# A change to a kernel

A Trainium2 kernel in raw Bass for eight cores. Each change is traced through the code before it is run; then its result is given, and at the end why.

## The inputs

From the reference program:

~~~python
kernel_name = 'mk_recurrent_d2_jaxref_r8_0ba7a1'
~~~

The reference program's inputs, by name, type and shape, before any split over the cores:

~~~text
L0_attn_x: float32 [4, 256, 512]
L0_attn_wq: float32 [512, 512]
L0_attn_wk: float32 [512, 512]
L0_attn_wv: float32 [512, 512]
L0_attn_wo: float32 [512, 512]
L0_ffn_gate_w: float32 [8, 512]
L0_ffn_gate_b: float32 [8]
L0_ffn_expert_w: float32 [8, 512, 512]
L0_ffn_expert_b: float32 [8, 512]
L1_attn_w_qkv: float32 [768, 512]
L1_attn_b_qkv: float32 [768]
L1_attn_w_dense: float32 [512, 512]
L1_attn_b_dense: float32 [512]
L1_ffn_router_w: float32 [4, 512]
L1_ffn_A: float32 [4, 16, 512]
L1_ffn_B: float32 [4, 512, 16]
~~~

## The kernel

This version passes the check below. Parts that the changes do not touch are left out, as marked.

~~~python
from collections import namedtuple
from contextlib import ExitStack
import numpy as np
import concourse.bass as bass
from concourse import mybir
from concourse.alu_op_type import AluOpType as ALU
F32 = mybir.dt.float32
F16 = mybir.dt.float16
BF16 = mybir.dt.bfloat16
U32 = mybir.dt.uint32
ACT = mybir.ActivationFunctionType
AX = mybir.AxisListType
CORES = 8
BATCH, SEQ, C = 4, 256, 512
P = 128
TILES = SEQ // P
CH = C // P
QT = (TILES, 1)
HEADS, HD = 32, 16
KV_HEADS = 8
GROUP = 4
PAIRS = GROUP // 2
GROUPS = HEADS // GROUP
BLK = 64
MAXROW = 3 * HD
FLAG = MAXROW + 2
BIG = 32768.0
VW = 2 * HD + 1
EXPERTS = 8
# ... lines 30 to 39 left out
LATE = W_QKV0 // 512
UNITS = EXPERTS + 1
ROUTER_AT = EXPERTS
A_AT = EXPERTS + LORA
W_SMALL = A_AT + LORA * RANK
# ... lines 45 to 50 left out
def build(nc, a):
    ctx = ExitStack()
    with ctx:
# ... lines 54 to 57 left out
        w_all = sb("w_all", [P, EXPERTS, 2, CH, 512], F16)
# ... lines 59 to 71 left out
        identb = sb("identb", [P, P], BF16)
        ones = sb("ones", [P, P], F16)
        upper = sb("upper", [P, P], F16)
        mask_qk = sb("mask_qk", [P, P], BF16)
        mask_kq = sb("mask_kq", [P, P], BF16)
# ... lines 77 to 86 left out
        xT = sb("xT", [P, 2, CH, SEQ], F16)
        xT_at = nc.sbuf_base - 2 * CH * SEQ * 2
        xs = [[nc.alloc_sbuf_tensor_at(f"xs{i}{c}", [P, SEQ], F16, offset=xT_at + 2 * SEQ * (CH * i + c)) for c in range(CH)] for i in range(2)]
        x_nat = ffn[:].rearrange("p t n -> p (t n)").bitcast(F16).rearrange("p (i t n) -> p i t n", i=2, t=TILES)
        aT = [sb(f"aT{l}", [P, 2, CH, P * QT[l]], F16) for l in range(2)]
        qs = [sb(f"qs{l}", [P, QT[l], HEADS, BLK], F16) for l in range(2)]
        ks0, ks1 = sb("ks0", [P, TILES, HEADS, BLK], F16), sb("ks1", [P, TILES, KV_HEADS, 2, BLK], F16)
        ks = [ks0[:], ks1[:].rearrange("p t h r k -> p t (h r) k")]
        y_split = ks0[:].rearrange("p t h k -> p (t h k)")[:, 0:2 * TILES * C].rearrange("p (i t n) -> p i t n", i=2, t=TILES)
# ... lines 96 to 102 stand in the diff
        rot, cosx = p32, p32[:, W_QKV1:2 * W_QKV1]
        p_his = sb("p_his", [P, 2, 3 * 512], F16)
        p_hi = [p_his[:, i, :] for i in range(2)]
        x32T = p_his[:].rearrange("p i n -> p (i n)").bitcast(F32)[:, 0:CH * SEQ].rearrange("p (c n) -> p c n", c=CH)
        p_lo = sb("p_lo", [P, 3 * 512], F16)
        perm = p_lo[:, 0:TILES * SEQ].rearrange("p (t n) -> p t n", t=TILES)
        iota = p_lo[:, TILES * SEQ:(TILES + 1) * SEQ]
        permT = sb("permT", [P, TILES, SEQ], F16)
        recip = sb("recip", [P, TILES, GROUP])
        attn = [sb(f"attn{l}", [P, QT[l], P]) for l in range(2)]
        logits = [sb(f"logits{l}", [P, QT[l], 8]) for l in range(2)]
        top = [sb(f"top{l}", [P, QT[l], 8]) for l in range(2)]
        top_at = [sb(f"top_at{l}", [P, QT[l], 8], U32) for l in range(2)]
        top_f = [sb(f"top_f{l}", [P, QT[l], 2]) for l in range(2)]
        chosen = sb("chosen", [P, TILES, EXPERTS], F16)
        below = sb("below", [P, TILES, EXPERTS], F16)
        place = sb("place", [P, TILES, EXPERTS])
        slot_of = sb("slot_of", [P, TILES])
        early = sb("early", [P, EXPERTS])
        first = sb("first", [P, 1], mybir.dt.int32)
        twice = sb("twice", [P, EXPERTS])
        apart = sb("apart", [P, EXPERTS])
        mine = sb("mine", [P, UNITS])
        chosenT = sb("chosenT", [EXPERTS, SEQ], F16)
# ... lines 127 to 135 left out
        psBW = ps("psBW", [P, 4, 512])
        psB, psW = psBW[:, 0:3, :], psBW[:, 3, :]
        psS = ps("psS", [P, 2, 512])
        psT = ps("psT", [P, 512])
        psO = ps("psO", [P, 512])
        tT = psT[:, :].bitcast(F16)
        o_ps = psO[:, 0:TILES * GROUP * (HD + 1)].rearrange("p (t h v) -> p t h v", t=TILES, h=GROUP)
        both = """x_in xn bn mv var rstd xt_ps xt_hi xt_lo proj small rope v_hi v_lo qk_hi qk_again qk_lo cleared logits top top_at top_f
            attn at_ps at_hi at_lo out th gated weighed"""
        one = """const x_32 x_out w_hi w_lo ones made masks rot cosx swap flags
# ... lines 146 to 152 stand in the diff
        pieces, until = [], {}
        def block_of(e):
            return (e + LATE) % EXPERTS
        def weight(name, dst, src, at, width):
            step = SLOT // width
            for c in range(0, CH, step):
                pieces.append((dst[:, :, c:c + step, at:at + width], src[c // step]))
            until[name] = len(pieces)
        def small_weight(name, dst, src):
            pieces.append((dst, src))
            until[name] = len(pieces)
        for part in range(3):
            weight(f"qkv0_{part}", w_all[:, part], a["w_qkv0"][part], 0, 512)
# ... lines 166 to 168 left out
        for e in range(EXPERTS):
            weight(f"exp{e}", w_all[:, block_of(e)], a["w_exp"][e], 0, 512)
# ... lines 171 to 176 left out
        def piece(i):
            dst, src = pieces[i]
# ... lines 179 to 199 left out
        def stacked(l, part, lo, hi):
            src = heads(rot, lo, hi)
# ... lines 202 to 211 left out
        def score_banks(l):
            return 3 if l == 0 else 2
# ... lines 214 to 232 left out
        def banked(jobs, order):
            out, i = [], 0
            for x in jobs:
# ... lines 236 to 241 left out
                if x[0] == "gather":
                    out.append(((3, 5)[x[1]], *x))
                    continue
                out.append((order[i % len(order)], *x))
# ... lines 246 to 256 left out
        K_AT = PAIRS * SEQ
        def turned_queries(l):
            w = P * QT[l]
            return tT[:, 0:PAIRS * w].rearrange("p (j n) -> p j n", j=PAIRS)
        def turned_chunk(l):
            return psW[:, 0:P * TILES] if l == 0 else psT[:, K_AT // 2:K_AT // 2 + P * QT[l]]
# ... lines 263 to 269 stand in the diff
        def exact_place(x):
            at, w = (0, 3 * 512) if x.layer == 0 else (2 * 512 * (x.group % 2), 2 * 512)
            return p32[:, at:at + w]
        def high_place(x):
            if x.layer == 1 and x.group % 3 == 2:
                return kT[1][:].rearrange("p j r n -> p (j r n)")
            return p_hi[x.group % (2, 3)[x.layer]][:, 0:512 * score_banks(x.layer)]
        def last_in_high_place(x):
            return x.n - 1 if x.layer == 0 or x.group < 2 else x.n - 2
        def low_place(x):
            if x.layer == 0 and x.group % 2 == 1:
                return w_o1[:].rearrange("p i c n -> p (i c n)")[:, 0:3 * 512]
            if x.group % 2 == 0:
                return p_lo[:, 0:512 * score_banks(x.layer)]
            return kT[0][:].rearrange("p j r n -> p (j r n)")
        SHARED = (GROUPS - 1, TILES * GROUPS - 1)
        def low_share(x):
            w = 512 * score_banks(x.layer)
            return w if x.n not in SHARED else w // 2
        def last_low(x):
            return max(x.n - 1, 0) if x.layer == 0 else max(GROUPS, x.n - 1)
# ... lines 291 to 308 left out
        @block.gpsimd
        def _(pool):
            pool.memset(minus_half[:], -0.5).then_inc(s["masks"], 1)
            pool.memset(mask_qk[:], 0.0).then_inc(s["masks"], 1)
            pool.memset(mask_kq[:], 0.0).then_inc(s["masks"], 1)
            pool.wait_ge(s["masks"], 3)
            pool.affine_select(out=mask_qk[:], in_=mask_qk[:], compare_op=ALU.is_ge, fill=NEG, base=0,
                               pattern=[[-1, P]], channel_multiplier=1).then_inc(s["masks"], 1)
            pool.affine_select(out=mask_kq[:], in_=mask_kq[:], compare_op=ALU.is_ge, fill=NEG, base=0,
                               pattern=[[1, P]], channel_multiplier=-1).then_inc(s["masks"], 1)
            def clear(l):
                for t in range(TILES):
                    pool.memset(ks[l][:, t, :, MAXROW:FLAG], 1.0)
                    last = pool.memset(ks[l][:, t, :, FLAG + 1:BLK], 0.0)
                for t in range(QT[l]):
# ... lines 324 to 332 stand in the diff
            pool.wait_ge(s["upper"], 1)
            pool.affine_select(out=upper[:], in_=upper[:], compare_op=ALU.is_gt, fill=0.0, base=0,
                               pattern=[[1, P]], channel_multiplier=-1).then_inc(s["upper"], 1)
            def rms(l, lo, hi, count):
                pool.wait_ge(s[f"var{l}"], count)
                pool.tensor_tensor(rstd[:, lo:hi], var_eps[:, lo:hi], minus_half[:, lo:hi], ALU.pow).then_inc(s[f"rstd{l}"], 1)
            def job(_, kind, *at):
# ... lines 340 to 342 left out
                elif kind == "stack":
                    l, t, part = at
                    if l == 0:
                        m = number0(t, part)
                        lo, hi = 512 * m, 512 * (m + 1)
                    else:
                        m, lo, hi = PROJ1[t, part]
                    pool.wait_ge(s[f"qk_hi{l}"], m + 1)
                    dst, src, low = stacks(l, t, part), stacked(l, part, lo, hi), (2 if part == 1 else 1) * HD
                    pool.tensor_tensor(dst[..., low:low + HD], src, dst[..., 0:HD], ALU.subtract).then_inc(s[f"qk_lo{l}"], 1)
# ... lines 353 to 359 left out
            def run0(these):
                pool.wait_ge(s["gather"], 2)
# ... lines 362 to 368 stand in the diff
            for t in range(TILES):
                rms(0, t, t + 1, t + 1)
            clear(1)
            program(job, run0, run1)
        @block.scalar
        def _(act):
            so_far = Pieces()
            def split(up_to):
                for i in so_far.until(up_to):
                    act.wait_ge(*staged(i))
                    if i == until[f"exp{EXPERTS - LATE - 1}"]:
                        act.wait_ge(s["v_ps"], TILES)
                    dst, src = piece(i)
                    act.activation(dst[:, 0], src, ACT.Copy, scale=WS).then_inc(s["w_hi"], 1)
            def job(bank, kind, *at):
                ps = bank_of[bank]
                half = ps.bitcast(F16)
                if kind in ("weights", "high"):
                    split(*at)
                elif kind == "turn":
                    l, t = at
                    act.wait_ge(s[f"xt_ps{l}"], done(l, t))
                    if l == 0:
                        act.activation(x32T[:, :, t * P:(t + 1) * P], ps.rearrange("p (c n) -> p c n", c=CH),
                                       ACT.Copy, scale=XS * WS).then_inc(s["x_32"], 1)
                    act.activation(xT[:, 0, :, t * P:(t + 1) * P], ps.rearrange("p (c n) -> p c n", c=CH),
                                   ACT.Copy, scale=XS).then_inc(s[f"xt_hi{l}"], 1)
                elif kind == "proj":
                    l, t, part = at
                    if l == 0 and part < 2:
# ... lines 399 to 404 left out
                        act.activation(dst2[:, :, 1], src2[:, :, 0], ACT.Copy, scale=rope0[:, t, 2:3]).then_inc(s["rot"], 1)
                    elif l == 0:
                        act.wait_ge(s["v_ps"], t + 1)
                        act.activation(vs[0][:, t, :, 0:HD], heads(ps, 0, 512), ACT.Copy, scale=OUT).then_inc(s["v_hi0"], 1)
                    elif part == 1:
                        act.wait_ge(s["proj1"], PROJ1[t, part][0] + 1)
                        act.activation(vs[1][:, t, :, 0:HD], heads(ps, 128, 256), ACT.Copy, scale=OUT).then_inc(s["v_hi1"], 1)
                elif kind == "stack":
                    l, t, part = at
                    if l == 0:
                        m = number0(t, part)
                        lo, hi = 512 * m, 512 * (m + 1)
                    else:
                        m, lo, hi = PROJ1[t, part]
                    dst = stacks(l, t, part)
                    act.wait_ge(s[f"rope{l}"], m + 1)
                    act.activation(dst[..., 0:HD], stacked(l, part, lo, hi), ACT.Copy).then_inc(s[f"qk_hi{l}"], 1)
                    j = 1 if part == 1 else 2
                    act.activation(dst[..., j * HD:(j + 1) * HD], stacked(l, part, lo, hi), ACT.Copy).then_inc(s[f"qk_again{l}"], 1)
                elif kind == "natural":
                    act.wait_ge(s["xn0"], TILES)
                    act.activation(x_nat[:, 0], xn[:], ACT.Copy, scale=XS).then_inc(s["nat_hi"], 1)
                elif kind == "gather" and at[0] == 0:
                    act.wait_ge(s["gather"], 1)
                    for c in range(CH):
                        last = act.activation(xs[0][c][:], psBW[:, c // 2, SEQ * (c % 2):SEQ * (c % 2 + 1)], ACT.Copy)
                    last.then_inc(s["xs_hi"], 1)
                elif kind == "chosen":
                    act.wait_ge(s["chosen_T"], 1)
                    act.activation(permT[:], half[:, 0:TILES * SEQ].rearrange("p (t n) -> p t n", t=TILES), ACT.Copy, scale=XS * WS).then_inc(s["permT"], 1)
                    act.activation(chosenT[:], half[0:EXPERTS, TILES * SEQ:(TILES + 1) * SEQ], ACT.Copy, scale=XS).then_inc(s["chosenT"], 1)
                elif kind == "split_y":
                    t, = at
                    act.wait_ge(s["mixed"], UNITS - 1 + t)
                    act.activation(y_split[:, 0, t, :], ffn[:, t, :], ACT.Copy, scale=OUT).then_inc(s["y_hi"], 1)
# ... lines 440 to 446 left out
                elif kind == "queries" and at[0] == 0:
                    act.wait_ge(s["queries1"], 1)
                    act.activation(qT1[:, 0:GROUPS // 2, :, :], half.rearrange("p (g j n) -> p g j n", j=PAIRS, n=P),
# ... lines 450 to 458 stand in the diff
                elif kind == "delta":
                    act.wait_ge(s["delta"], 1)
                    act.activation(th[:, 1, :], ps, ACT.Tanh, scale=0.5 * OUT).then_inc(s["th1"], 1)
            def turned(x):
                act.wait_ge(s["t1"], x.n + 1)
                act.activation(qT[x.group % 2][:], turned_queries(x.layer), ACT.Copy).then_inc(s["q_t"], 1)
            def with_maxima(x):
                act.wait_ge(s["t2"], x.n + 1)
                act.activation(qmT[:, :, 0:P * QT[x.layer]], turned_queries(x.layer), ACT.Copy).then_inc(s["qm_t"], 1)
            def softmax(x, part):
                n, w = x.n, score_banks(x.layer)
                scale = HD ** -0.5 if x.layer == 0 else 1.0 / HD
                src = scores_place(x).rearrange("p a n -> p (a n)")
                if part == 0:
# ... lines 473 to 475 left out
                    act.activation(high_place(x), src, ACT.Exp, scale=scale).then_inc(s["p_hi"], 1)
                else:
# ... lines 478 to 481 left out
                    act.activation(exact_place(x), src, ACT.Exp, scale=scale).then_inc(s["p32"], 1)
            def chunk_hi(x):
                l, c = x.layer, x.group // 2
                act.wait_ge(s[f"at_ps{l}"], c + 1)
                act.activation(aT[l][:, 0, c, :], turned_chunk(l), ACT.Copy, scale=XS).then_inc(s[f"at_hi{l}"], 1)
# ... lines 487 to 528 left out
        def _(dve):
# ... lines 530 to 533 left out
            def split(up_to):
                for i in so_far.until(up_to):
                    dst, src = piece(i)
# ... lines 537 to 541 left out
            def norm_var(l, lo, hi, count):
# ... lines 543 to 546 left out
                dve.tensor_scalar(var_eps[:, lo:hi], mv[:, lo:hi, 1], EPS, None, ALU.add).then_inc(s[f"var{l}"], 1)
# ... lines 548 to 551 left out
            def largest(l):
                wait_alone(f"logits{l}", QT[l])
                for t in range(QT[l]):
                    dve.max(top[l][:, t, :], logits[l][:, t, :]).then_inc(s[f"top{l}"], 1)
                wait_alone(f"top{l}", QT[l])
                for t in range(QT[l]):
                    dve.max_index(top_at[l][:, t, :], top[l][:, t, :], logits[l][:, t, :]).then_inc(s[f"top_at{l}"], 1)
                dve.wait_ge(s[f"top_at{l}"], QT[l])
# ... lines 560 to 565 left out
            def choose():
                largest(0)
                dve.wait_ge(s["top_f0"], 1)
                for t in range(TILES):
                    dve.tensor_scalar(chosen[:, t, :], iota8, top_f[0][:, t, 0:1], None, ALU.is_equal)
                    last = dve.tensor_scalar(below[:, t, :], iota8, top_f[0][:, t, 0:1], None, ALU.is_gt)
                last.then_inc(s["chosen"], 1)
            def slots_of(ps):
                dve.wait_ge(s["ranks"], 1)
                rank, start = ps[:, 0:TILES * EXPERTS].rearrange("p (t e) -> p t e", t=TILES), ps[:, TILES * EXPERTS:(TILES + 1) * EXPERTS]
                dve.tensor_tensor(place[:], rank, chosen[:], ALU.mult).then_inc(s["place"], 1)
                dve.tensor_scalar(early[:], start, XS * P, None, ALU.is_lt).then_inc(s["early"], 1)
                dve.wait_ge(s["place"], 1)
                dve.tensor_reduce(slot_of[:], place[:], AX.X, ALU.add).then_inc(s["slot_of"], 1)
                dve.wait_ge(s["early"], 1)
                with nc.allow_low_precision(reason="a whole number up to 8"):
                    dve.tensor_reduce(first[:], early[:], AX.X, ALU.add).then_inc(s["first"], 1)
                dve.wait_ge(s["slot_of"], 1)
                for t in range(TILES):
                    last = dve.tensor_scalar(perm[:, t, :], iota, slot_of[:, t:t + 1], None, ALU.is_equal)
                last.then_inc(s["perm"], 1)
# ... lines 587 to 606 left out
            def gates():
# ... lines 608 to 620 left out
                dve.tensor_tensor(each, each, r_gate[:].unsqueeze(2).broadcast_to([P, LORA, RANK]), ALU.mult).then_inc(s["mid"], 1)
# ... lines 622 to 634 left out
            def job(bank, kind, *at):
# ... lines 636 to 661 left out
                elif kind == "gather" and at[0] == 1:
                    dve.wait_ge(s["gather"], 2)
                    for c in range(CH):
                        last = dve.tensor_copy(xs[1][c][:], psBW[:, 2 + c // 2, SEQ * (c % 2):SEQ * (c % 2 + 1)])
                    last.then_inc(s["xs_lo"], 1)
# ... lines 667 to 677 left out
                elif kind == "proj":
                    l, t, part = at
                    if l == 0 and part < 2:
                        m = number0(t, part)
                        dst = rot[:, 512 * m:512 * (m + 1)]
# ... lines 683 to 685 left out
                    if l == 1:
                        n_h, half = KV_HEADS if part == 1 else HEADS // 2, HD // 2
                        w = HD * n_h
                        m, at_lo, at_hi = PROJ1[t, part]
                        dst = heads(rot, at_lo, at_hi)
# ... lines 691 to 693 left out
                        for lo in (0, half):
                            hi = half - lo
# ... lines 696 to 698 left out
                        dve.tensor_tensor(heads(cosx, at_lo, at_hi), heads(ps, 0, w),
                                          cos1[:, t, :].unsqueeze(1).broadcast_to([P, n_h, HD]), ALU.mult).then_inc(s["cosx"], 1)
# ... lines 701 to 704 left out
                    if part == (2, 1)[l]:
                        lo, hi = (0, 512) if l == 0 else (128, 256)
# ... lines 707 to 709 left out
                elif kind == "expert":
                    u, = at
                    dve.wait_ge(s["expert"], u + 1)
# ... lines 713 to 717 left out
                    dst = ffn[:].rearrange("p t n -> p (t n)")[:, bass.ds(in_second(u) * (C // EXPERTS), C)] if u < EXPERTS else ffn[:, 1, :]
# ... lines 719 to 738 left out
                elif kind == "queries" and at[0] == 1:
                    dve.wait_ge(s["queries1"], 2)
                    dve.tensor_copy(qT1[:, GROUPS // 2:GROUPS, :, :],
                                    ps.bitcast(F16).rearrange("p (g j n) -> p g j n", j=PAIRS, n=P)).then_inc(s["q_in"], 1)
# ... lines 743 to 751 stand in the diff
                                             op0=ALU.add, op1=ALU.mult).then_inc(s["gated1"], 1)
                elif kind == "out1":
                    dve.wait_ge(s["gated1"], 1)
# ... lines 755 to 758 left out
                    dve.wait_ge(s["weighed1"], 1)
                    dve.tensor_tensor(result, result, x0[:, 1, :], ALU.add).then_inc(s["final"], 1)
            def k_turned(x):
# ... lines 762 to 780 stand in the diff
                w = QT[l]
                if n:
# ... lines 783 to 788 left out
                at = GROUP * HD * (g % 2)
                dst = attn[l][:, :, at:at + GROUP * HD].rearrange("p t (h d) -> p t h d", d=HD)
                dve.tensor_tensor(dst, o_ps[:, 0:w, :, 0:HD], recip[:, 0:w].unsqueeze(3).broadcast_to([P, w, GROUP, HD]),
                                  ALU.mult).then_inc(s[f"attn{l}"], 1)
            def low_rest(x):
                lo, hi = low_share(x), 512 * score_banks(x.layer)
                dve.wait_ge(s["p32"], x.n + 1)
                dve.wait_ge(s["pv"], last_low(x))
                dve.tensor_tensor(low_place(x)[:, lo:hi], exact_place(x)[:, lo:hi], high_place(x)[:, lo:hi],
                                  ALU.subtract).then_inc(s["p_lo_rest"], 1)
            def chunk_lo(x):
                l, c = x.layer, x.group // 2
# ... lines 801 to 805 left out
                return (EXPERTS - loaded[0] + u) & EXPERTS
            def run0(these):
# ... lines 808 to 825 stand in the diff
                        k_turned(these[k + 2])
                    split(split_by[2 * k + 2])
                    job(0, "expert", k)
# ... lines 829 to 832 left out
                job(7, "expert", EXPERTS)
# ... lines 834 to 837 left out
            def run1(these):
                maxima(these[0])
                for k in range(GROUPS + 1):
                    if k + 1 < GROUPS:
                        maxima(these[k + 1])
# ... lines 843 to 851 left out
                            job(*x)
                outputs(these[GROUPS - 1])
# ... lines 854 to 862 stand in the diff
            dve.memset(ones[:], XS).then_inc(s["ones"], 1)
            for t in range(TILES):
# ... lines 865 to 869 left out
            dve.tensor_copy(identb[:], ident32).then_inc(s["made"], 1)
            program(job, run0, run1)
        @block.tensor
        def _(pe):
            def keep_warm(out, n):
                for _ in range(n):
                    pe.matmul(out, ones[:], ones[:].unsqueeze(1).broadcast_to([P, GROUP, P]), start=True, stop=True)
# ... lines 877 to 880 left out
            def product(out, lhs, t, w, lo, start=True, part=(0, STEPS)):
                at = slice(t * P, (t + 1) * P)
# ... lines 883 to 905 left out
            def turn_q(x):
                q, g, w = qs[x.layer], x.group, QT[x.layer]
                for j in range(PAIRS):
                    for t in range(w):
                        h = GROUP * g + 2 * j
                        at = (j * w + t) * P
                        last = pe.transpose(tT[:, at:at + P], q[:, t, h:h + 2, :].rearrange("p h k -> p (h k)"), ident16[:])
                return last
            def turn_qk(x):
                g, n = x.group, x.n
# ... lines 916 to 923 left out
                for t in range(TILES):
                    for j in range(PAIRS):
                        at, h = K_AT + j * SEQ + t * P, GROUP * g + 2 * j
                        last = pe.transpose(tT[:, at:at + P], ks0[:, t, h:h + 2, :].rearrange("p h k -> p (h k)"), ident16[:])
                last.then_inc(s["t1"], 1)
            def scores(x, lo=0, hi=3):
                l, k, n = x
                used = maxima_before(n)
                if l == 0:
# ... lines 933 to 959 stand in the diff
                if n:
                    pe.wait_ge(s["p32"], last_in_place(x))
# ... lines 962 to 987 stand in the diff
                pe.wait_ge(s["p_lo"], n + 1)
                if low_share(x) < 512 * score_banks(l):
# ... lines 990 to 992 left out
                free(6)
                if n:
                    pe.wait_ge(s[f"attn{(n - 1) // GROUPS}"], (n - 1) % GROUPS + 1)
                for h in range(GROUP):
                    v = GROUP * g + h if l == 0 else g
                    for i in range(QT[l]):
# ... lines 999 to 1007 stand in the diff
                                      skip_group_check=True)
                            last = pe.matmul(o_ps[:, i, h, :], low_place(x)[:, at:at + P], vs[l][:, kt, v, 0:HD + 1], start=False,
                                             stop=kt == t, skip_group_check=True)
                last.then_inc(s["pv"], 1)
            def turn_chunk(x):
                l, g, _ = x
                if l == 0:
                    free(0)
# ... lines 1016 to 1019 left out
                for t in range(QT[l]):
                    last_ = pe.transpose(turned_chunk(l)[:, t * P:(t + 1) * P], attn[l][:, t, :], ident32)
                last_.then_inc(s[f"at_ps{l}"], 1)
            def taken(kind, *at):
# ... lines 1024 to 1029 left out
                    if l == 1:
                        return s["rope1"], PROJ1[t, part][0] + 1
                    return (s["v_lo0"], t + 1) if part == 2 else (s["rope0"], number0(t, part) + 1)
# ... lines 1033 to 1039 stand in the diff
                    return s["gated0"], done(1, at[0])
                if kind == "ranks":
                    return s["perm"], 1
# ... lines 1043 to 1048 left out
            def free(bank):
                if bank in held:
                    pe.wait_ge(*held.pop(bank))
            def job(bank, kind, *at, lo=0, hi=STEPS):
                if not on_pe((kind, *at)):
                    return
                ps = bank_of[bank]
                half = ps.bitcast(F16)
                if lo == 0 and kind != "out0_rest":
                    free(bank)
                if hi == STEPS and kind not in ("out0", "keep_warm"):
                    held[bank] = taken(kind, *at)
# ... lines 1061 to 1069 left out
                elif kind == "small":
# ... lines 1071 to 1073 left out
                    for i in range(QT[l]):
                        width = EXPERTS if l == 0 else W_SMALL - ROUTER_AT
# ... lines 1076 to 1129 left out
                elif kind == "expert":
# ... lines 1131 to 1135 left out
                    unit_product(ps, u).then_inc(s["expert"], 1)
# ... lines 1137 to 1150 left out
                elif kind == "out0":
# ... lines 1152 to 1154 left out
                    pe.wait_ge(s["s_max"], maxima_before(GROUPS))
# ... lines 1156 to 1162 left out
                elif kind == "queries":
# ... lines 1164 to 1170 left out
                    last_.then_inc(s["queries1"], 1)
                elif kind == "keys":
# ... lines 1173 to 1179 left out
                    last_.then_inc(s["keys1"], 1)
                elif kind == "mid":
                    pe.wait_ge(s["mid_lo"], 1)
                    pe.wait_ge(s["p32"], TILES * GROUPS - 1)
                    pe.transpose(half[:, 0:P], mid16[:].rearrange("p a n -> p (a n)"), ident16[:]).then_inc(s["mid_ps"], 1)
                elif kind == "delta":
                    pe.wait_ge(s["w_lo"], halves(N))
                    pe.wait_ge(s["s_max"], maxima_before(TILES * GROUPS))
# ... lines 1188 to 1191 left out
                elif kind == "out1":
                    pe.wait_ge(s["at_lo1"], hi // 3)
                    last_ = product(ps, aT[1], 0, w_o1, 0, start=False, part=(lo, hi))
                    if hi == STEPS:
                        last_.then_inc(s["out1"], 1)
            loaded = []
            def run0(these):
                turn_qk(these[0])
                for x in banked(lead, (2,)):
# ... lines 1201 to 1224 stand in the diff
                job(7, "expert", EXPERTS)
                values(these[GROUPS - 1])
                job(out0_bank(1), "out0", 1)
                turn_chunk(these[GROUPS - 1])
                job(y_bank(1), "y", 1)
            def run1(these):
                pe.wait_ge(s["at_lo0"], CH)
                scores(these[0])
# ... lines 1233 to 1240 stand in the diff
                        if k > 4:
# ... lines 1242 to 1247 stand in the diff
                    if 0 < k < GROUPS:
                        for x in beside1.get(k, []):
                            job(*x)
                    if k == GROUPS:
                        job(*end[0], lo=0, hi=3)
# ... lines 1253 to 1258 left out
                job(*end[0], lo=3, hi=6)
                values(these[GROUPS - 2])
                job(*end[0], lo=6, hi=STEPS - 3)
# ... lines 1262 to 1264 left out
            def out1_bias(bank, _):
                pe.wait_ge(s["s_max"], maxima_before(TILES * GROUPS))
                add_row(bank_of[bank], B_O)
            def job_or_rest(bank, kind, *at):
                job(bank, kind, *at, lo=STEPS - 3 if kind == "out1" else 0)
            program(job_or_rest, run0, run1)
def kernel(**inputs):
# ... lines 1272 to 1274 left out
    rows = np.arange(W_QKV1).reshape(KV_HEADS, GROUP + 2, HD)
    order = np.concatenate([rows[:, :GROUP].ravel(), rows[:, GROUP].ravel(), rows[:, GROUP + 1].ravel()])
# ... lines 1277 to 1301 left out
    for core in range(CORES):
        b, half = divmod(core, TILES)
# ... lines 1304 to 1320 left out
~~~

## The check

Each version is built for the chip and then run in the instruction-level simulator with its race detector on. The run must end, and the outputs must be finite and agree with the reference within bounds. A version can fail by a data race, a semaphore race, a deadlock, NaN or inf, wrong values, a read of memory that it has not written, or a refusal by the build. The simulator fills memory that was never written with NaN and refuses most reads of bytes that still belong to an earlier tile.

## Change 1, to the kernel above

~~~diff
--- before.py
+++ after.py
@@ -96,7 +96,8 @@
         vs = [sb("vs0", [P, TILES, HEADS, VW], F16), sb("vs1", [P, TILES, KV_HEADS, VW], F16)]
         qT = [sb(f"qT{i}", [P, PAIRS, SEQ], F16) for i in range(2)]
         kT = [sb(f"kT{i}", [P, PAIRS, 2, SEQ], F16) for i in range(2)]
-        kT1 = w_all[:, LATE].rearrange("p a c (r n) -> p (a c) r n", r=2)
+        kT0 = [k[:].rearrange("p j r n -> p (j r n)")[:, 0:PAIRS * SEQ].rearrange("p (j n) -> p j n", j=PAIRS) for k in kT]
+        kT1 = w_all[:, LATE].rearrange("p a c (r n) -> p (a c) r n", r=2)[:, :, 0, :]
         qT1 = w_all[:, LATE + 1].rearrange("p a c (j n) -> p (a c) j n", j=PAIRS)[:, :, :, 0:P]
         qmT = sb("qmT", [P, PAIRS, SEQ], F16)
         p32 = sb("p32", [P, 4 * 512])
@@ -146,7 +147,7 @@
             mid_raw chosen chosen_T chosenT permT ranks place slot_of early first perm upper nat_hi nat_lo gather xs_hi xs_lo sel twice apart mine ffn_in expert mixed y_hi y_lo y_ps resid
             t1 q_t k_t s_ps s_max t2 qm_t st p32 p_hi p_lo p_lo_rest pv recip
             r_bias r_exp r_first r_sel r_eg r_sum r_rec r_gate mid mid_hi mid_lo mid_ps midT delta v_ps final
-            queries1 keys1 q_in k_in off_diag"""
+            queries1 keys1 q_in k_in odd_late"""
         names = one.split() + [n + l for n in both.split() for l in "01"] + [f"staged{i}" for i in range(SLOTS)]
         s = {n: ctx.enter_context(nc.semaphore("s_" + n)) for n in names}
         block = ctx.enter_context(nc.Block())
@@ -263,7 +264,11 @@
         def queries(x, pair):
             return qT[x.group % 2][:, pair, :] if x.layer == 0 else qT1[:, x.group, pair, :]
         def keys(x, pair):
-            return kT[x.group % 2][:, pair, :, :] if x.layer == 0 else kT1[:, x.group, :, :]
+            return kT0[x.group % 2][:, pair, :] if x.layer == 0 else kT1[:, x.group, :]
+        def late_at(l, e, kt, j):
+            if l == 0:
+                return 512 * e + SEQ * j if kt == 0 else 2 * 512 + PAIRS * P * e + P * j
+            return 512 * e + PAIRS * P * kt + P * j
         def scores_place(x):
             at = 0 if x.layer == 0 else 2 * (x.group % 2)
             return psBW[:, at:at + score_banks(x.layer), :]
@@ -324,9 +329,6 @@
                     pool.memset(qs[l][:, t, :, MAXROW:FLAG], 0.0)
                     last = pool.memset(qs[l][:, t, :, FLAG + 1:BLK], 0.0)
                 last.then_inc(s[f"cleared{l}"], 1)
-            def clear_keys():
-                pool.wait_ge(s["expert"], UNITS)
-                pool.memset(w_all[:, LATE].rearrange("p a c n -> p (a c n)").bitcast(F32), 0.0).then_inc(s["off_diag"], 1)
             clear(0)
             pool.iota(iota, [[int(XS), SEQ]], base=0, channel_multiplier=0, allow_small_or_imprecise_dtypes=True)
             pool.memset(upper[:], XS).then_inc(s["upper"], 1)
@@ -362,7 +364,6 @@
                 pool.memset(ffn[:], 0.0).then_inc(s["ffn_in"], 1)
                 for x in these:
                     low_parts(x)
-                clear_keys()
             def run1(these):
                 for x in these:
                     low_parts(x)
@@ -450,9 +451,9 @@
                                    ACT.Copy).then_inc(s["q_in"], 1)
                 elif kind == "keys":
                     at = slice(at[0] * KV_HEADS // 2, (at[0] + 1) * KV_HEADS // 2)
-                    act.wait_ge(s["keys1"], at.start // (KV_HEADS // 2) + 1)
-                    act.wait_ge(s["off_diag"], 1)
-                    act.activation(kT1[BLK:P, at, 1, :], half.rearrange("p (h n) -> p h n", n=SEQ)[BLK:P], ACT.Copy).then_inc(s["k_in"], 1)
+                    if at.start:
+                        act.wait_ge(s["keys1"], 2)
+                        act.activation(kT1[:, at, :], half.rearrange("p (h n) -> p h n", n=SEQ), ACT.Copy).then_inc(s["k_in"], 1)
                 elif kind == "mid":
                     act.wait_ge(s["mid_ps"], 1)
                     act.activation(midT[:], half[:, 0:P], ACT.Copy).then_inc(s["midT"], 1)
@@ -743,9 +744,10 @@
                 elif kind == "keys":
                     half = ps.bitcast(F16).rearrange("p (h n) -> p h n", n=SEQ)
                     at = slice(at[0] * KV_HEADS // 2, (at[0] + 1) * KV_HEADS // 2)
-                    dve.wait_ge(s["keys1"], at.start // (KV_HEADS // 2) + 1)
-                    dve.wait_ge(s["off_diag"], 1)
-                    dve.tensor_copy(kT1[0:BLK, at, 0, :], half[0:BLK]).then_inc(s["k_in"], 1)
+                    if at.start == 0:
+                        dve.wait_ge(s["keys1"], 1)
+                        dve.wait_ge(s["expert"], UNITS)
+                        dve.tensor_copy(kT1[:, at, :], half).then_inc(s["k_in"], 1)
                 elif kind == "delta":
                     dve.wait_ge(s["th1"], 1)
                     dve.scalar_tensor_tensor(out=th[:, 1, :], in0=th[:, 1, :], scalar=1.0, in1=ps,
@@ -762,19 +764,18 @@
                 dve.wait_ge(s["q_t"], x.n + 1)
                 if x.n > 1:
                     dve.wait_ge(s["st"], x.n - 1)
-                dst, src = kT[x.group % 2], tT[:, K_AT:K_AT + PAIRS * SEQ].rearrange("p (j n) -> p j n", j=PAIRS)
-                dve.tensor_copy(dst[0:BLK, :, 0, :], src[0:BLK])
-                dve.tensor_copy(dst[BLK:P, :, 1, :], src[BLK:P]).then_inc(s["k_t"], 1)
+                dve.tensor_copy(kT0[x.group % 2], tT[:, K_AT:K_AT + PAIRS * SEQ].rearrange("p (j n) -> p j n", j=PAIRS)).then_inc(s["k_t"], 1)
             def maxima(x, lo=0, hi=3):
                 at, first, q = maxima_before(x.n), GROUP * x.group, qs[x.layer]
                 for j in range(lo, min(hi, score_banks(x.layer))):
                     dve.wait_ge(s["s_ps"], at + j + 1)
                     if x.layer == 0 and j == 0:
-                        out, src = q[:, 0, first:first + GROUP, MAXROW], psS[:, at % 2, :].rearrange("p (h k) -> p h k", h=GROUP)
+                        out = q[:, 0, first:first + GROUP, MAXROW].rearrange("p (j e) -> p e j", e=2)
+                        src = psS[:, :, 0:PAIRS * P].rearrange("p e (j k) -> p e j k", j=PAIRS)
                     else:
-                        pair = j - (x.layer == 0)
-                        out = q[:, QT[x.layer] - 1, first + PAIRS * pair:first + PAIRS * (pair + 1), MAXROW]
-                        src = psS[:, (at + j) % 2, :].rearrange("p (h k) -> p h k", h=PAIRS)
+                        e = j - (x.layer == 0)
+                        out = q[:, QT[x.layer] - 1, first:first + GROUP, MAXROW].rearrange("p (j e) -> p e j", e=2)[:, e, :]
+                        src = psS[:, e, :].rearrange("p (j k) -> p j k", j=PAIRS)
                     dve.tensor_reduce(out, src, AX.X, ALU.max, negate=True).then_inc(s["s_max"], 1)
             def outputs(x):
                 l, g, n = x
@@ -808,18 +809,18 @@
                 k_turned(these[0])
                 for x in banked(lead, (2,)):
                     job(*x)
-                maxima(these[0], 0, 2)
+                maxima(these[0], 0, 1)
                 k_turned(these[1])
-                maxima(these[0], 2, 3)
+                maxima(these[0], 1, 3)
                 split(split_by[0])
                 dve.wait_ge(s["first"], 1)
                 loaded.append(dve.value_load(first[0:1, 0:1], min_val=1, max_val=EXPERTS))
                 for k in range(GROUPS):
                     if k + 1 < GROUPS:
-                        maxima(these[k + 1], 0, 2)
+                        maxima(these[k + 1], 0, 1)
                     split(split_by[2 * k + 1])
                     if k + 1 < GROUPS:
-                        maxima(these[k + 1], 2, 3)
+                        maxima(these[k + 1], 1, 3)
                     if k > 2 and k % 2 == 1:
                         chunk_lo(these[k - 2])
                     if k + 2 < GROUPS:
@@ -854,9 +855,6 @@
                 for x in beside1[GROUPS]:
                     job(*x)
                 chunk_lo(these[GROUPS - 1])
-            for i in range(2):
-                dve.memset(kT[i][BLK:P, :, 0, :], 0.0)
-                dve.memset(kT[i][0:BLK, :, 1, :], 0.0)
             for l in range(2):
                 dve.memset(vs[l][:, :, :, HD:HD + 1], 1.0)
             dve.memset(logits[1][:, :, LORA:8], NEG)
@@ -933,27 +931,26 @@
                     pe.wait_ge(s["k_t"], n + 1)
                 elif k % (GROUPS // 2) == 0:
                     pe.wait_ge(s["q_in"], k // (GROUPS // 2) + 1)
-                    pe.wait_ge(s["k_in"], 2 * (k // (GROUPS // 2) + 1))
-                for i in range(lo, min(hi, score_banks(l))):
-                    u = used + i
-                    free(1 + u % 2)
-                    if u > 1:
-                        pe.wait_ge(s["s_max"], u - 1)
-                    bank = psS[:, u % 2, :]
-                    if l == 0 and i == 0:
-                        pe.matmul(bank.rearrange("p (h k) -> p h k", h=GROUP), identb[:], mask_qk[:].unsqueeze(1).broadcast_to([P, GROUP, P]),
-                                  start=True, stop=False, skip_group_check=True)
-                        for j in range(PAIRS):
-                            last = pe.matmul(bank[:, 2 * P * j:2 * P * (j + 1)].rearrange("p (h k) -> p h k", h=2), queries(x, j)[:, 0:P],
-                                             keys(x, j)[:, :, 0:P], start=False, stop=True, skip_group_check=True)
-                        last.then_inc(s["s_ps"], 1)
-                    else:
-                        j = i - (l == 0)
-                        bank = bank.rearrange("p (h k) -> p h k", h=2)
-                        pe.matmul(bank[:, :, P:SEQ], identb[:], mask_qk[:].unsqueeze(1).broadcast_to([P, 2, P]), start=True, stop=False,
+                    pe.wait_ge(s["k_in"], k // (GROUPS // 2) + 1)
+                free(1)
+                free(2)
+                for t in range(TILES - QT[l], TILES):
+                    first = 0 if t == 0 else score_banks(l) - 2
+                    if not lo <= first < hi:
+                        continue
+                    pe.wait_ge(s["s_max"], used + first)
+                    width, at = P * (t + 1), P * (t - TILES + QT[l])
+                    for e in range(2):
+                        bank = psS[:, e, 0:PAIRS * width].rearrange("p (j k) -> p j k", j=PAIRS)
+                        pe.matmul(bank[:, :, P * t:width], identb[:], mask_qk[:].unsqueeze(1).broadcast_to([P, PAIRS, P]), start=True, stop=False,
                                   skip_group_check=True)
-                        pe.matmul(bank, queries(x, j)[:, P * (QT[l] - 1):P * QT[l]], keys(x, j), start=False, stop=True,
-                                  skip_group_check=True).then_inc(s["s_ps"], 1)
+                    for j in range(PAIRS):
+                        for e in range(2):
+                            rows = slice(BLK * e, BLK * (e + 1))
+                            last = pe.matmul(psS[:, e, j * width:(j + 1) * width], queries(x, j)[rows, at:at + P], keys(x, j)[rows, 0:width],
+                                             start=False, stop=True, skip_group_check=True)
+                            if j == PAIRS - 1 and (e == 1 or t == TILES - 1):
+                                last.then_inc(s["s_ps"], 1)
             def scores_t(x):
                 l, k, n = x
                 pe.wait_ge(s["qm_t"], n + 1)
@@ -962,26 +959,26 @@
                 place = scores_place(x)
                 for bank in ((3, 4, 5) if l == 0 else ((3, 4), (5, 0))[k % 2]):
                     free(bank)
+                def block(e, kt, j):
+                    rows = slice(BLK * e, BLK * (e + 1))
+                    lo, width = late_at(l, e, kt, j), P * (QT[l] - kt * (QT[l] - 1))
+                    return pe.matmul(place[:].rearrange("p a n -> p (a n)")[:, lo:lo + width], keys(x, j)[rows, P * kt:P * (kt + 1)],
+                                     qmT[rows, j, P * QT[l] - width:P * QT[l]], start=False, stop=True, skip_group_check=True)
+                for e in range(2):
+                    bank = place[:, e, :].rearrange("p (j q) -> p j q", j=PAIRS)[:, :, 0:P] if l == 0 else place[:, e, PAIRS * P:].rearrange("p (j q) -> p j q", j=PAIRS)
+                    pe.matmul(bank, identb[:], mask_kq[:].unsqueeze(1).broadcast_to([P, PAIRS, P]), start=True, stop=False, skip_group_check=True)
                 if l == 0:
-                    for j in range(PAIRS):
-                        out = place[:, j, :].rearrange("p (h q) -> p h q", h=2)
-                        pe.matmul(out[:, :, 0:P], identb[:], mask_kq[:].unsqueeze(1).broadcast_to([P, 2, P]), start=True, stop=False,
-                                  skip_group_check=True)
-                        for h in range(2):
-                            pe.matmul(out[:, h, :], keys(x, j)[:, h, 0:P], qmT[:, j, :], start=False, stop=True, skip_group_check=True)
+                    pe.matmul(place[:, 2, :].rearrange("p (h q) -> p h q", h=GROUP), identb[:],
+                              mask_kq[:].unsqueeze(1).broadcast_to([P, GROUP, P]), start=True, stop=False, skip_group_check=True)
+                    order = [(0, 0, 0), (1, 1, 0), (1, 1, 1), (0, 0, 1), (1, 0, 0), (1, 0, 1), (0, 1, 0), (0, 1, 1)]
                 else:
-                    for j in range(PAIRS):
-                        for h in range(2):
-                            pe.matmul(place[:, 0, P * (2 * j + h):P * (2 * j + h + 1)], keys(x, j)[:, h, 0:P], qmT[:, j, 0:P],
-                                      start=True, stop=True, skip_group_check=True)
-                bank = place[:, 2 - l, :]
-                at = P * (QT[l] - 1)
-                pe.matmul(bank.rearrange("p (h q) -> p h q", h=GROUP), identb[:],
-                          mask_kq[:].unsqueeze(1).broadcast_to([P, GROUP, P]), start=True, stop=False, skip_group_check=True)
-                for j in range(PAIRS):
-                    for h in range(2):
-                        last = pe.matmul(bank[:, P * (2 * j + h):P * (2 * j + h + 1)], keys(x, j)[:, h, P:SEQ],
-                                         qmT[:, j, at:at + P], start=False, stop=True, skip_group_check=True)
+                    order = [(e, kt, j) for kt in range(TILES) for j in range(PAIRS) for e in range(2)]
+                for e, kt, j in order:
+                    if l == 0 and (e, kt, j) == (0, 1, 0):
+                        pe.wait_ge(s["odd_late"], n + 1)
+                    last = block(e, kt, j)
+                    if l == 0 and (e, kt, j) == (1, 1, 1):
+                        last.then_inc(s["odd_late"], 1)
                 last.then_inc(s["st"], 1)
             def values(x):
                 l, g, n = x
@@ -999,9 +996,9 @@
                         t = i + TILES - QT[l]
                         for kt in range(t + 1):
                             if l == 0:
-                                at = SEQ * h + P * t if kt == 0 else GROUP * SEQ + P * h
+                                at = late_at(0, h % 2, kt, h // 2) + P * t * (1 - kt)
                             else:
-                                at = 512 * kt + P * h
+                                at = late_at(1, h % 2, kt, h // 2)
                             pe.matmul(o_ps[:, i, h, :], high_place(x)[:, at:at + P], vs[l][:, kt, v, 0:HD + 1], start=kt == 0, stop=False,
                                       skip_group_check=True)
                             pe.matmul(o_ps[:, i, h, 0:HD], high_place(x)[:, at:at + P], vs[l][:, kt, v, HD + 1:VW], start=False, stop=False,
@@ -1033,7 +1030,7 @@
                 if kind == "expert":
                     return s["mixed"], at[0] + 1
                 if kind in ("queries", "keys"):
-                    return (s["q_in"], at[0] + 1) if kind == "queries" else (s["k_in"], 2 * (at[0] + 1))
+                    return (s["q_in"], at[0] + 1) if kind == "queries" else (s["k_in"], at[0] + 1)
                 if kind == "out0_rest":
                     return s["weighed0"], done(1, at[0])
                 if kind == "y":
@@ -1201,24 +1198,24 @@
                     job(*x)
                 pe.wait_ge(s["first"], 1)
                 loaded.append(pe.value_load(first[0:1, 0:1], min_val=1, max_val=EXPERTS))
-                scores(these[0], 0, 2)
+                scores(these[0], 0, 1)
                 turn_qk(these[1])
                 job(6, "chosen")
-                scores(these[0], 2, 3)
+                scores(these[0], 1, 3)
                 for k in range(GROUPS):
                     pe.wait_ge(s["s_max"], maxima_before(k + 1))
                     if k + 1 < GROUPS:
                         pe.wait_ge(s["k_t"], k + 2)
                     turn_q(these[k]).then_inc(s["t2"], 1)
                     if k + 1 < GROUPS:
-                        scores(these[k + 1], 0, 2)
+                        scores(these[k + 1], 0, 1)
                     if k + 2 < GROUPS:
                         turn_qk(these[k + 2])
                     if k > 2 and k % 2 == 1:
                         turn_chunk(these[k - 2])
                     scores_t(these[k])
                     if k + 1 < GROUPS:
-                        scores(these[k + 1], 2, 3)
+                        scores(these[k + 1], 1, 3)
                     job(0, "expert", k)
                     if k:
                         values(these[k - 1])
@@ -1233,8 +1230,6 @@
                 for x in beside1[0]:
                     job(*x)
                 for k in range(GROUPS + 1):
-                    if k + 1 < GROUPS:
-                        scores(these[k + 1])
                     if k < GROUPS:
                         pe.wait_ge(s["s_max"], maxima_before(these[k].n + 1))
                         pe.wait_ge(s["qm_t"], these[k].n)
@@ -1242,6 +1237,8 @@
                             pe.wait_ge(s["at_lo1"], (k - 3) // 2)
                         free(7)
                         turn_q(these[k]).then_inc(s["t2"], 1)
+                        if k + 1 < GROUPS:
+                            scores(these[k + 1])
                         scores_t(these[k])
                     if k < GROUPS and k > 1:
                         values(these[k - 2])
~~~

### Trace

1. The diff, in order.
 - `kT0` views the first 512 columns of each `kT`, and `kT1` keeps only half `r=0` of the `w_all[:, LATE]` view.
 - Semaphore `off_diag` becomes `odd_late`.
 - `keys` drops its pair-of-halves dimension; `late_at` gives column offsets.
 - `clear_keys` and its call leave the pool.
 - Scalar now copies only keys half 1, vector only half 0.
 - `k_turned` becomes one copy.
 - `maxima` reads `psS` by parity `e`.
 - The splits 0–2/2–3 become 0–1/1–3.
 - The `kT` memsets go.
 - `scores` and `scores_t` use 64-row matmuls, with `values` offsets to match.
 - The `k_in` targets halve.
 - In `run1`, `scores(these[k + 1])` moves behind `turn_q`.

2. Is zero-fill still needed? The old code contracted 128 rows against keys with one half zeroed. The new matmuls take `rows = slice(BLK * e, BLK * (e + 1))` of both operands, so only the head's own 64 rows enter. `k_turned` writes all 128 rows of `kT0`, [P,2,256]. Both `keys` copies write `kT1[:, at, :]`, 4 heads × 256, from `half` of 1024 fp16. `ks1` holds two blocks per KV head, so rows 0–63 and 64–127 each hold a key copy. No zeroed column is read now. The `high_place` and `low_place` views still take all 1024 columns of `kT`, whose allocation is unchanged.

3. Score counts, layer 0. `score_banks` is 3. For t=0, `first` = 0 and width = 128; the only increment comes at j=1, e=1, giving 1. For t=1, `first` = 1 and width = 256; increments come at j=1 for e=0 and for e=1, giving 2. The sum is 3, matching the waits `at + j + 1` for j=0,1,2. `scores(x, 0, 1)` runs t=0 and `scores(x, 1, 3)` runs t=1. Layer 1 has only t=1, `first` = 0, and 2 increments for 2 maxima.

4. Can a bank be overwritten before it is read? t=0 waits `s_max >= used`; t=1 waits `used + 1`, which the j=0 reduction over both banks supplies. The next group waits for all three. After the first t=1 increment vector reads bank e=0 while the last matmul writes e=1: different banks. `free(1)` and `free(2)` cover both.

5. Does the t=0 increment on e=1 cover e=0? The TensorE skill page states that matmuls complete in program order, including across tiles. The increment is on the last one, so yes.

6. Written bits in `scores`. The mask uses `start=True` on columns `P*t:width` of each pair. At t=1 that is 128–255 and 384–511; the bits of the whole bank are cleared first. The products then cover 0–255 and 256–511 with `start=False`: unmasked columns overwrite and masked ones add. This agrees with the PSUM skill page's per-column rule.

7. Can two row tiles meet in one bank? In `scores`, e=0 goes only to bank 0 of `psS` and e=1 only to bank 1. The masks take all 128 rows, and so share row groups with both tiles. In layer 1 `late_at` gives `512*e + 256*kt + 128*j`, so bank again equals e.

8. Layer 0 of `scores_t` is different: kt=1 places at 1024 + 256e + 128j, so bank 2 receives both parities. The order is e=0 to bank 0, then (1,1,0) and (1,1,1) to bank 2, then bank 0, then bank 1 twice, then (0,1,0) to bank 2. The PSUM skill page warns that writes from different row tiles into one bank collide. Before (0,1,0) stands `pe.wait_ge(s["odd_late"], n + 1)`, and (1,1,1) increments it on completion. For n=0 the target is 1, for n=7 it is 8, one increment per layer-0 group. The increment precedes the wait on the same queue, so the wait cannot block for ever. This closes the collision.

9. Written regions in `scores_t`. Layer 0, kt=0: width 256 at 0, 256, 512 and 768, with the mask on each first 128. kt=1: width 128 against `qmT` columns 128–255, and bank 2 fully masked. Layer 1: the mask covers 256–511 of each bank, and the kt=0 blocks at 0 and 128 find cleared bits. All columns that Exp reads are written.

10. Do `values` offsets agree? For h=3, kt=0, t=1: late_at(0,1,0,1) = 768, plus 128 = 896, the second query tile of e=1, j=1. For kt=1: 1024+256+128 = 1408. Head 2j+e matches the order of `turn_q`. `maxima` writes `(j e) -> p e j`, so its four outputs return to their own heads.

11. `k_in` now gets one increment from vector (half 0) and one from scalar (half 1). Could half 1's increment satisfy `k_in >= 1`? PE's `free(bank)` waits on the earlier target if both jobs share a bank; the bank assignment is left out. The old version had increments of half 1 that could likewise have been counted early for half 0, so the same ordering was required. `q_in` also has one increment from each engine. No printed line shows half 1 running ahead.

12. Removing `clear_keys` also removes the wait on `expert`. Vector half 0 now waits `s["expert"], UNITS` itself. Scalar half 1 waits `keys1 >= 2`, which PE increments after its expert products in queue order, provided the omitted job order runs keys after experts; the vector's own wait accords with that.

13. Does moving `scores(k+1)` in `run1` make a cycle? Vector issues `maxima(k+1)` ahead of its jobs at iteration k. PE now meets `qm_t`, for k>4 `at_lo1 >= (k-3)//2`, and `free(7)` before those scores. `qm_t` comes from scalar after an earlier `t2`, independent of maxima k+1. At k=5 the wait needs one `chunk_lo`, at k=7 two. If they sit in vector iterations 4 and 6 it is met; those lines are left out. For bank 7, jobs of iteration k−1 are drained before `maxima(k+1)`. Only something in `beside1[0]` held on bank 7 could close a cycle, and its banks are not printed. This stays an open risk, not a finding.

14. Kernel operands: 64-row tiles start at partitions 0 or 64; outputs fit one bank (256 columns); the vector reduction takes one PSUM input, with SBUF output. The layer-0 split keeps PE and vector orders matched: scores t=0, maxima j=0, then scores t=1.

15. Forecast: no printed line yields a fault. The riskiest new access is the second row tile's write into layer 0's third late bank, closed by `pe.wait_ge(s["odd_late"], n + 1)`. The remaining doubt is a deadlock through the reordered `run1`. A pass is expected.

Verdict before the run: it passes the check (chance of passing: 75 in 100).

### Result

The version passed the check. It also gave the right result on a Trainium2 chip.

## Why change 1 passed

A near version failed with a data race:

~~~text
PsumBankConflict: PSUM bank conflict (core 0): PE WRITE(psBW) and the earlier PE WRITE(psBW) both use PSUM bank 2, partitions 0-31, and nothing orders them: the earlier instruction is PE instruction #190 and engine PE is only synchronized with PE instructions through #170. PSUM collision: two Tensor Engine matmuls from different row tiles (stationary operands at SBUF partitions 64 and 0, tiling mode 64x128) write the same PSUM bank quadrant (partitions 0-127 and 0-127) without ordering. The PE array runs different row tiles of one tiling mode concurrently; on trn2 this is NRT error 1004 (PSUM_COLLISION) at 4 or more fp32 columns per matmul and silently wrong sums at 1-2 columns.
[cut]
~~~

From that version to this one:

~~~diff
--- before.py
+++ after.py
@@ -148,5 +148,5 @@
             t1 q_t k_t s_ps s_max t2 qm_t st p32 p_hi p_lo p_lo_rest pv recip
             r_bias r_exp r_first r_sel r_eg r_sum r_rec r_gate mid mid_hi mid_lo mid_ps midT delta v_ps final
-            queries1 keys1 q_in k_in"""
+            queries1 keys1 q_in k_in odd_late"""
         names = one.split() + [n + l for n in both.split() for l in "01"] + [f"staged{i}" for i in range(SLOTS)]
         s = {n: ctx.enter_context(nc.semaphore("s_" + n)) for n in names}
@@ -975,5 +975,9 @@
                     order = [(e, kt, j) for kt in range(TILES) for j in range(PAIRS) for e in range(2)]
                 for e, kt, j in order:
+                    if l == 0 and (e, kt, j) == (0, 1, 0):
+                        pe.wait_ge(s["odd_late"], n + 1)
                     last = block(e, kt, j)
+                    if l == 0 and (e, kt, j) == (1, 1, 1):
+                        last.then_inc(s["odd_late"], 1)
                 last.then_inc(s["st"], 1)
             def values(x):
~~~

The easiest place to break is the third bank of layer 0 in `scores_t`. For `kt == 1`, `late_at` returns `2 * 512 + PAIRS * P * e + P * j`, so both parities land there, at 1024, 1152, 1280 and 1408. Parity `e` takes its stationary keys from `rows = slice(BLK * e, BLK * (e + 1))`, at partition 0 or 64. These are two row tiles.

The PSUM skill page says that two TensorE writes from different row tiles into one bank and quadrant collide, and that software must keep them apart. Queue order does not.

The version holds because block (1, 1, 1) runs `last.then_inc(s["odd_late"], 1)`, and `pe.wait_ge(s["odd_late"], n + 1)` stands before (0, 1, 0). The targets run from 1 to 8, with one increment per layer-0 group, queued ahead of its wait.

The near version differs only in that semaphore, its increment and its wait. Its message names two PE writes to `psBW`, bank 2, with stationary operands at partitions 64 and 0 in mode 64x128. The blocks are likely (1, 1, 1) or (1, 1, 0) against (0, 1, 0) or (0, 1, 1); the message gives only instruction #190.

Elsewhere the printed offsets keep each parity in its own bank: `psS[:, e, ...]` in `scores`, `512 * e` in the rest of `late_at`.

The trace in hindsight. The forecast was right. Step 8 decided it: it found both parities in bank 2, the block order and the wait that separates them, and the near version's message reports exactly that collision. 

Steps 11, 12 and 13 rested partly on left-out lines: the banks of the `keys` jobs, the order of `keys` after the expert products, and the contents of `beside1[0]` with the place of `chunk_lo`. The passing run settles for the simulator that the moved `scores(these[k + 1])` does not deadlock and that the `k_in` counts are met without a reported race. The chip run separately gave the right result.

To carry over. When full-height matmuls are split into 64-row tiles, list which row tile writes each PSUM bank. Where two row tiles of one tiling mode share a bank and quadrant, look for a semaphore wait on the first tile's completion or an explicit drain between them, since TensorE queue order is not enough.
